# A change to a kernel

A Trainium2 kernel in raw Bass. Each change is traced through the code before it is run; then its result is given, and at the end why.

## The inputs

The reference program's inputs, by name, type and shape:

~~~text
L0_attn_x: float32 [16, 512, 128]
L0_attn_Wq: float32 [128, 128]
L0_attn_bq: float32 [128]
L0_attn_Wk: float32 [128, 128]
L0_attn_bk: float32 [128]
L0_attn_Wv: float32 [128, 128]
L0_attn_bv: float32 [128]
L0_attn_Wo: float32 [128, 128]
L0_attn_bo: float32 [128]
L0_ffn_gate_w: float32 [8, 128]
L0_ffn_w1: float32 [8, 512, 128]
L0_ffn_w2: float32 [8, 128, 512]
L0_ffn_w3: float32 [8, 512, 128]
~~~

## The kernel

This version passes the check below. Parts that the changes do not touch are left out, as marked.

~~~python
from contextlib import ExitStack
import numpy as np
import concourse.bass as bass
from concourse import mybir
P = 128
NB, L, D = 16, 512, 128
NH = 16
DK = D // NH
NT = NB * L
QC = L // P
HG = 4
NG = NH // HG
VW = 32
PARTS = 3
KR = PARTS * PARTS * DK
KPLANES = 2 * PARTS
MB = 3
MR = 2
E, F = 8, 512
FC = F // P
HALVES = 2
TK = HALVES * P
REGION = NT + TK
FULL = 2 * NT // TK - (E - 1)
TILES = FULL + (2 * NT - FULL * TK) // P + E - 1
ROUTED = NB - 3
FIRST = 2 * ROUTED * L // TK - (E - 1)
ROW = 132
SKIP = 1 << 20
IDLE = 24
EPS = 1e-5
JITTER2 = 0.02
SCALE = float(1.0 / np.sqrt(np.float32(DK)))
BIG = 3.0e38
def layer(nc, xT, x, wqT, wkT, wvT, woT, bq, bk, bv, bo, gateT, w1T, w3T, w2T, out):
    f32, bf16, i32 = mybir.dt.float32, mybir.dt.bfloat16, mybir.dt.int32
    ALU, ACT, AXX = mybir.AluOpType, mybir.ActivationFunctionType, mybir.AxisListType.X
    q_parts_d = nc.dram_tensor("q_parts_d", [2, PARTS, DK, NH * L], bf16).ap()
    k_parts_d = nc.dram_tensor("k_parts_d", [2, KPLANES, DK, NH * L], bf16).ap()
    y_d = nc.dram_tensor("y_d", [2 * NT, D], f32).ap()
    rows_d = nc.dram_tensor("rows_d", [E * REGION + E * TK, ROW], f32).ap()
# ... lines 42 to 45 left out
    with ctx:
        def sb(name, shape, dt=f32):
            return ctx.enter_context(nc.sbuf_tensor(name + "_sb", shape, dt))
        def sem(name):
            return ctx.enter_context(nc.semaphore(name))
        regions = [sb(f"region{n}", [P, E * F]) for n in range(4)]
        QS = [regions[n][:, :].bitcast(bf16).rearrange("p (h q) -> p h q", h=NH) for n in (0, 1)]
        KS = [regions[n][:, :].bitcast(bf16).rearrange("p (h q) -> p h q", h=NH) for n in (2, 3)]
        W1, W3, W2 = regions[0], regions[2], regions[1]
        pt_flat = [sb(f"probs{n}", [P, HG * QC * L]) for n in range(2)]
        PT = [t[:, :].rearrange("p (j c q) -> p j c q", j=HG, c=QC) for t in pt_flat]
# ... lines 57 to 68 left out
        upper = sb("upper", [P, P])
        ones = sb("ones", [P, P])
        maxima_sb = [sb(f"{n}_maxima", [P, MB, L], bf16) for n in "qk"]
        QM, KM = ([t[:, n, :] for n in range(MB)] for t in maxima_sb)
        full = [sb(f"full_{n}", [P, L]) for n in "qk"]
        qk_parts = [sb(f"{n}_parts", [P, PARTS, L], bf16) for n in "qk"]
        VE = [sb(f"values{n}", [P, QC, NH, VW]) for n in range(2)]
# ... lines 76 to 80 left out
        TN = sb("TN", [P, NG, L // VW, VW])
# ... lines 82 to 90 left out
        LL = sb("logits", [P, 2, QC, E])
# ... lines 92 to 96 left out
        H = sb("H", [P, 2, QC, E])
# ... lines 98 to 109 left out
        XE = [sb(f"sent{n}", [P, QC, 2, ROW]) for n in range(2)]
# ... lines 111 to 119 left out
        def table(words):
            first = table_at[0]
            table_at[0] += words
            return table_words[:, first:table_at[0]]
# ... lines 124 to 128 left out
        def psum(name, banks):
            return ctx.enter_context(nc.psum_tensor(name, [P, banks, L], f32))
        mx_ps = psum("mx_ps", HG)
        ring_ps = [psum(f"ring_ps{n}", 1) for n in range(3)]
        acc_ps = psum("acc_ps", 1)
        def carve(n, at, words):
            return pt_flat[n][:, at:at + words]
        RING, YRING = 6, 3
        values_flat = VE[0][:, :, :, :].rearrange("p c h v -> p (c h v)")
        XG = [values_flat[:, n * HALVES * ROW:(n + 1) * HALVES * ROW].rearrange("p (w r) -> p w r", w=HALVES)
              for n in range(RING)]
        parts_flat = [t[:, :, :].rearrange("p t q -> p (t q)").bitcast(f32) for t in qk_parts]
        XGT = [parts_flat[1][:, n * TK:(n + 1) * TK] for n in range(2)]
        XB = [QM[0].bitcast(f32), QM[1].bitcast(f32),
              values_flat[:, RING * HALVES * ROW:RING * HALVES * ROW + TK], parts_flat[1][:, 2 * TK:3 * TK]]
        BRING = len(XB)
        at = 0
        SG = [carve(0, at + n * FC * TK, FC * TK).rearrange("p (c q) -> p c q", c=FC) for n in range(2)]
        at += 2 * FC * TK
        HH = [carve(0, at + n * FC * TK, FC * TK).rearrange("p (c q) -> p c q", c=FC) for n in range(2)]
        at += 2 * FC * TK
        YO = [carve(0, at + n * TK, TK).rearrange("p (w d) -> p w d", w=HALVES) for n in range(YRING)]
# ... lines 151 to 153 left out
        def tile_by_expert(first, last):
            words = (last - first) * E
            return [parts_flat[0][0:1, n * words:(n + 1) * words].rearrange("p (t e) -> p t e", e=E) for n in range(2)]
        FRING, RRING = 6, 4
        def carve3(n):
            return carve(1, n * L, L).rearrange("p (c d) -> p c d", c=QC)
        Y0, Y1 = ([carve3(FRING * k + n) for n in range(FRING)] for k in range(2))
        RES = [carve3(2 * FRING + n) for n in range(RRING)]
# ... lines 162 to 189 left out
        s_xg = [sem(f"xg_loaded{n}") for n in range(RING)]
        s_xb_in = [sem(f"row_blocks_loaded{n}") for n in range(BRING)]
        s_turned, s_xgt_ready, s_xgt = sem("rows_turned"), sem("xgt_ready"), sem("xgt_drained")
        s_up, s_lin, s_silu, s_h = sem("up_ready"), sem("lin_ready"), sem("silu_done"), sem("h_done")
# ... lines 194 to 201 left out
        UNITS, STEPS = NB * NG, 2 * QC
        PERIODS = range(-3 * NG, NB * NG)
        def is_unit(u):
            return 0 <= u < UNITS
        def is_seq(b):
            return 0 <= b < NB
        BEHIND = {(0, 3): ("k1", 2), (1, 3): ("v0", 1), (1, 5): ("v1", 1), (1, 7): ("px", -2),
                  (2, 5): ("wo0", -1), (2, 7): ("wo1", -1), (3, 3): ("q0", 3), (3, 5): ("q1", 3), (3, 7): ("k0", 3)}
        ONCE = {(-2 * NG, 4): ("gc", 0), (-2 * NG + 1, 0): ("gw", 0)}
        ROUTE = {(0, 0): range(0, 3), (0, 2): range(3, 6), (0, 4): range(6, 9), (1, 0): range(9, 10), (1, 4): range(10, 13),
# ... lines 212 to 230 left out
        TAIL_RING = {(1, 1): ("px", NB - 2), (5, 0): ("wo0", NB - 1), (5, 1): ("wo1", NB - 1),
                     (15, 1): ("px", NB - 1)}
        TAIL = ring_count
# ... lines 234 to 236 left out
        def half(name):
            return slice(L // 2 * int(name[1]), L // 2 * (int(name[1]) + 1))
        def bank_of(n):
            return ring_ps[n % 3 if n < TAIL else 2][:, 0, :]
        def qk_loaded(u):
            return s_qk_loaded[u % (2 * NG)], UNIT_LOADS * (u // (2 * NG) + 1)
        def maxima_in(u):
            return s_maxima_in[u % MB], MAXIMA_LOADS * (u // MB + 1)
        def stored(b, which):
            return s_parts_stored[which], STORES[which] * (b + 1)
        def score_rows(t, g):
            return t[0:KR, HG * g:HG * (g + 1), :]
        def score_queries(b, g):
            return q_parts_d[b % 2, :, :, HG * g * L:HG * (g + 1) * L].rearrange("t d q -> (t d) q")\
                .unsqueeze(1).to_broadcast([PARTS * DK, PARTS, HG * L])
        def score_keys(b, g):
            first = k_parts_d[b % 2, 1:1 + PARTS, :, HG * g * L:HG * (g + 1) * L]
            return bass.AP(first.tensor, first.offset, [[NH * L, PARTS * DK], [DK * NH * L, PARTS], [1, HG * L]])
        def maxima_rows(t, u, j):
            return t[u % MB][VW * j:VW * (j + 1), :]
        def maxima_queries(u, j):
            b, h = u // NG, HG * (u % NG) + j
            return q_parts_d[b % 2, 0:2, :, h * L:(h + 1) * L].rearrange("t d q -> (t d) q")\
                .unsqueeze(1).to_broadcast([2 * DK, 2, L])
        def maxima_keys(u, j):
            b, h = u // NG, HG * (u % NG) + j
            first = k_parts_d[b % 2, 0:2, :, h * L:(h + 1) * L]
            return bass.AP(first.tensor, first.offset, [[NH * L, 2 * DK], [DK * NH * L, 2], [1, L]])
        def split_no(b, which):
            return 2 * b + which - (b > 0)
        def split_done(b, which):
            return (s_k0_split, 1) if (b, which) == (0, 1) else (s_split, split_no(b, which) + 1)
        def halves(t):
            return HALVES if t < FULL else 1
        def rows_in(t):
            return s_xg[t % RING], 16 * (t // RING + 1)
        def blocks_in(t):
            return s_xb_in[t % BRING], 16 * (P // VW) * (t // BRING + 1)
        def rows_out(t):
            return s_y_out[t % YRING], 16 * sum(halves(n) for n in range(t % YRING, t + 1, YRING))
        def is_tile(t):
            return 0 <= t < TILES
        SPARE, SENT = 16, 16 * 2 * QC
        NORM, LN, RT, SENT_STEPS, OFFS = 8, 2 * QC, 20, QC + 3, QC + 1
        block = ctx.enter_context(nc.Block())
        @block.sync
        def _(sp):
            def load_xT(b):
                if is_seq(b - 2):
                    sp.wait_ge(s_ring_ready, ring_at["v1", b - 2] + 1)
                sp.dma_start(xT_sb[b % 2][:, :], xT[:, b * L:(b + 1) * L]).then_inc(s_xT[b % 2], 16)
            load_xT(0)
            for dst, src in ((wq_sb, wqT), (wk_sb, wkT)):
                sp.dma_start(dst[:, :], src).then_inc(s_weights_qk, 16)
            for dst, src in ((wvg_sb[:, 0:D], wvT), (gate_sb[:, :], gateT)):
                sp.dma_start(dst, src).then_inc(s_weights, 16)
            for j in range(HG):
                sp.dma_start(wo_sb[VW * j:VW * (j + 1), :],
                             woT.rearrange("(g j d) n -> j g d n", j=HG, d=DK)[j]).then_inc(s_weights, 16)
            sp.dma_start(bv_sb[:, :], bv.to_broadcast([P, D])).then_inc(s_weights, 16)
            sp.dma_start(bo_sb[:, :], bo.to_broadcast([P, D])).then_inc(s_weights, 16)
            def load_x(b):
                if is_seq(b - 1):
                    sp.wait_ge(s_ysum, b)
                sp.dma_start(x_sb[:, :, :], x_b[b]).then_inc(s_x, 16)
            def store_parts(b, which):
                sp.wait_ge(*split_done(b, which))
                if is_seq(b - 2):
                    for g in range(NG):
                        sp.wait_ge(*qk_loaded(NG * (b - 2) + g))
                def by_head(planes):
                    return planes.rearrange("t d (h q) -> (d h) t q", q=L)
                if which == 0:
                    sp.dma_start(by_head(q_parts_d[b % 2]), qk_parts[0][:, :, :]).then_inc(s_parts_stored[0], 16)
                else:
                    for n, (i, j) in enumerate(((0, 1), (0, 2), (1, 0))):
                        parts = qk_parts[1][:, i:j + 1:j - i, :] if i < j else qk_parts[1][:, i::-1, :]
                        sp.dma_start(by_head(k_parts_d[b % 2, 2 * n:2 * n + 2]), parts).then_inc(s_parts_stored[1], 16)
            def load_maxima(u):
                b, g = divmod(u, NG)
                if g == 0:
                    for which in range(2):
                        sp.wait_ge(*stored(b, which))
                if u >= MB:
                    sp.wait_ge(s_mx_ready, QC * (u - MB + 1))
                s_loaded = maxima_in(u)[0]
                for j in range(HG):
                    if u >= MB:
                        sp.dma_start(maxima_rows(QM, u, j), maxima_queries(u, j)).then_inc(s_loaded, 16)
                    sp.dma_start(maxima_rows(KM, u, j), maxima_keys(u, j)).then_inc(s_loaded, 16)
            def load_qk(u):
                b, g = divmod(u, NG)
                if g == 0:
                    for which in range(2):
                        sp.wait_ge(*stored(b, which))
                if is_unit(u - 2 * NG):
                    sp.wait_ge(s_ring_ready, ring_at["st", u - 2 * NG, 15] + 1)
                else:
                    sp.wait_ge(s_ones, b % 2 + 1)
                s_loaded = qk_loaded(u)[0]
                if b > 0:
                    sp.dma_start(score_rows(QS[b % 2], g), score_queries(b, g)).then_inc(s_loaded, 16)
                sp.dma_start(score_rows(KS[b % 2], g), score_keys(b, g)).then_inc(s_loaded, 16)
            def move_negmax(u):
                b, g = divmod(u, NG)
                sp.wait_ge(s_m_split, u + 1)
                for t in range(MR):
                    sp.dma_start(QS[b % 2][KR + t:KR + t + 1, HG * g:HG * (g + 1), :]
                                 .rearrange("o h (c q) -> o (h c) q", c=QC),
                                 negmax_parts[u % 2][:, t, :]).then_inc(s_m_loaded[u % 2], 16)
            def load_weights(u, s_loaded, *weights):
                sp.wait_ge(s_ring_ready, ring_at["st", u, 15] + 1)
                words = slice(E * F // NG * (u % NG), E * F // NG * (u % NG + 1))
                for dst, src in weights:
                    sp.dma_start(dst[:, words], src[:, words]).then_inc(s_loaded, 16)
            for p in PERIODS:
                b, g = divmod(p, NG)
                if is_unit(p + 1):
                    move_negmax(p + 1)
                if g == 1 and is_seq(b - 1):
                    load_x(b - 1)
                if g == 1:
                    if is_seq(b + 2):
                        store_parts(b + 2, 0)
                    if b + 2 == 0:
                        store_parts(0, 1)
                if g == 2 and 2 < b + 3 < NB:
                    load_xT(b + 3)
                if g == 3 and 0 < b + 2 < NB:
                    store_parts(b + 2, 1)
                if (b, g) in ((-2, 2), (-1, 0)):
                    load_xT(b + 3)
                if 0 <= p + 6 < MB:
                    load_maxima(p + 6)
                if is_unit(p + 5):
                    load_qk(p + 5)
                if p + 4 >= MB and is_unit(p + 4):
                    load_maxima(p + 4)
                if UNITS - 2 * NG < p <= UNITS - NG:
                    load_weights(p - 1, s_w13, (W1, w1T), (W3, w3T))
                elif p > UNITS - NG:
                    load_weights(p - 1, s_w2, (W2, w2T))
            def pad_end(e):
                sp.wait_ge(s_ends, 1)
                end = sp.value_load(end_i[0:1, e:e + 1], min_val=0, max_val=E * REGION - TK)
                sp.dma_start(rows_d[bass.ds(end, P), :], padrow[:, :]).then_inc(s_pad, 16)
            load_x(NB - 1)
            sp.wait_ge(s_scattered, SPARE + SENT * ROUTED)
            sp.wait_ge(s_tab_done, 1)
            sp.wait_ge(s_pv_ready, UNITS - NG)
            sp.wait_ge(s_mx_ready, QC * UNITS)
            def first_row(t):
                return sp.value_load(row0_i[0:1, t:t + 1], min_val=0, max_val=E * REGION + (E - 1) * TK)
            def load_blocks(t):
                if t >= BRING:
                    sp.wait_ge(s_turned, t - BRING + 1)
                elif t == BRING - 1:
                    sp.wait_ge(*stored(NB - 1, 1))
                row = first_row(t)
                for i in range(P // VW):
                    sp.dma_start(XB[t % BRING][VW * i:VW * (i + 1), :].rearrange("s (j r) -> s j r", r=VW),
                                 rows_d[bass.ds(row, TK), VW * i:VW * (i + 1)].rearrange("(j s) r -> s j r", s=VW))\
                      .then_inc(s_xb_in[t % BRING], 16)
            def load_rows(t):
                if t >= RING:
                    sp.wait_ge(*rows_out(t - RING))
                row = first_row(t)
                sp.dma_start(XG[t % RING][:, 0:halves(t), :], rows_d[bass.ds(row, P * halves(t)), :]
                             .rearrange("(w p) r -> p w r", p=P)).then_inc(s_xg[t % RING], 16)
            for t in range(TILES):
                if t == BRING:
                    load_weights(UNITS - 1, s_w2, (W2, w2T))
                elif RING + 21 <= t < RING + 21 + E:
                    pad_end(t - RING - 21)
                elif t == FIRST:
                    sp.wait_ge(s_scattered, SPARE + SENT * NB)
                    sp.wait_ge(s_pad, 16 * E)
                    sp.wait_ge(s_tab_done, 3)
                if t < FULL:
                    load_blocks(t)
                for n in range(t - 2 if t <= FULL else t, t - 1 if t < FULL else t + 1):
                    if is_tile(n):
                        load_rows(n)
            for t in range(TILES - YRING, TILES):
                sp.wait_ge(*rows_out(t))
            sp.wait_ge(s_pv_ready, UNITS)
            def final_load(b):
                if b >= FRING:
                    sp.wait_ge(s_f_sum, b - FRING + 1)
                for s, rows in enumerate((Y0, Y1)):
                    sp.dma_start(rows[b % FRING], y_f[s, b]).then_inc(s_f_in[b % FRING], 16)
            def final_store(b):
                sp.wait_ge(s_f_norm, b + 1)
                sp.dma_start(out_f[b], RES[b % RRING]).then_inc(s_f_stored[b % RRING], 16)
            for b in range(FRING):
                final_load(b)
            for b in range(NB + 3):
                if b + FRING < NB:
                    final_load(b + FRING)
                if b >= 3:
                    final_store(b - 3)
            for b in range(NB - RRING, NB):
                sp.wait_ge(s_f_stored[b % RRING], 16 * (b // RRING + 1))
        @block.tensor
        def _(pe):
            def ring_bank(*what):
                n = ring_at[what]
                if n >= 3:
                    pe.wait_ge(s_ring_done, n - 2 if n < TAIL else n)
                return bank_of(n)
            def maxima(u, c):
                n = QC * u + c
                if n >= 1:
                    pe.wait_ge(s_mx_done, n)
                if c == 0:
                    pe.wait_ge(*maxima_in(u))
                q, k = QM[u % MB], KM[u % MB]
                for j in range(HG):
                    rows = slice(VW * j, VW * (j + 1))
                    last = nc.tensor.matmul(mx_ps[:, j, :], q[rows, P * c:P * (c + 1)], k[rows, :], start=True, stop=True)
                last.then_inc(s_mx_ready, 1)
            def scores(u, i):
                b, g = divmod(u, NG)
                h, c = HG * g + i // QC, i % QC
                bank = ring_bank("st", u, i)
                if i == 0:
                    pe.wait_ge(*qk_loaded(u))
                    pe.wait_ge(s_m_loaded[u % 2], 16 * MR * (u // 2 + 1))
                nc.tensor.matmul(bank, KS[b % 2][0:KR + MR, h, P * c:P * (c + 1)],
                                 QS[b % 2][0:KR + MR, h, :], start=True, stop=True).then_inc(s_ring_ready, 1)
            def values(u, c):
                b, g = divmod(u, NG)
                if c == 0:
                    if u > 0:
                        pe.wait_ge(s_acc_drained, u)
                    pe.wait_ge(s_v_step, 3 * (b + 1))
                pe.wait_ge(s_ring_done, ring_at["st", u, (HG - 1) * QC + c] + 1)
                for j in range(HG):
                    last = nc.tensor.matmul(acc_ps[VW * j:VW * (j + 1), 0, :], VE[b % 2][:, c, HG * g + j, :],
                                            PT[u % 2][:, j, c, :], start=(c == 0), stop=(c == QC - 1))
                if c == QC - 1:
                    last.then_inc(s_pv_ready, 1)
            def negmax_to_rows(u):
                bank = ring_bank("mT", u)
                pe.wait_ge(s_mx_done, QC * (u + 1))
                nc.tensor.transpose(bank[0:HG * QC, 0:P], rowmax[u % 2][:, :], ident[:, :])\
                  .then_inc(s_ring_ready, 1)
            def behind(name, b):
                bank = ring_bank(name, b)
                if name in ("q0", "q1", "k0", "k1"):
                    if name == "q0":
                        pe.wait_ge(s_xT[b % 2], 16 * (b // 2 + 1))
                    last = nc.tensor.matmul(bank[:, 0:L // 2], (wq_sb if name[0] == "q" else wk_sb)[:, :],
                                            xT_sb[b % 2][:, half(name)], start=True, stop=True)
                elif name == "gc":
                    pe.wait_ge(s_weights, s_weights_last)
                    pe.wait_ge(s_const, 1)
                    pe.wait_ge(s_woh, 1)
                    nc.tensor.matmul(bank[:, 0:E], centre[:, :], gate_sb[:, :], start=True, stop=True)
                    nc.tensor.transpose(bank[:, P:2 * P], wog_sb[:, 0:D], ident[:, :])
                    last = nc.tensor.transpose(bank[:, 2 * P:3 * P], bo_sb[:, :], ident[:, :])
                elif name == "gw":
                    pe.wait_ge(s_ring_done, ring_at["gc", b] + 1)
                    for n in range(2):
                        last = nc.tensor.matmul(bank[:, E * n:E * (n + 1)], ysum[:, n, :], wvg_sb[:, D:D + E],
                                                start=True, stop=True)
                elif name in ("v0", "v1"):
                    for i in range(QC // 2):
                        c = QC // 2 * int(name[1:]) + i
                        last = nc.tensor.matmul(bank[:, (D + E) * i:(D + E) * (i + 1)], xT_sb[b % 2][:, P * c:P * (c + 1)],
                                                wvg_sb[:, :], start=True, stop=True)
                elif name in ("wo0", "wo1"):
                    pe.wait_ge(s_at, b + 1)
                    if b == 0:
                        pe.wait_ge(s_ring_done, ring_at["gw", 0] + 1)
                    for i in range(QC // 2):
                        c = QC // 2 * int(name[2:]) + i
                        last = nc.tensor.matmul(bank[:, (D + E) * i:(D + E) * (i + 1)], attnT[:, P * c:P * (c + 1)],
                                                wog_sb[:, :], start=True, stop=True)
                elif name == "px":
                    pe.wait_ge(s_rt, RT * b + 12)
                    nc.tensor.matmul(bank[:, 0:QC * E], upper[:, :], Hs[:, :, :], start=True, stop=True)
                    last = nc.tensor.matmul(bank[:, QC * E:2 * QC * E], ones[:, :], Hs[:, :, :],
                                            start=True, stop=True)
                last.then_inc(s_ring_ready, 1)
            pe.wait_ge(s_weights_qk, s_weights_qk_last)
            for p in PERIODS:
                b, g = divmod(p, NG)
                for k in range(STEPS):
                    c = k // 2
                    if k % 2 == 0 and is_unit(p + 2):
                        maxima(p + 2, c)
                        if p + 2 in (0, 1):
                            for n in range(8):
                                nc.tensor.matmul(acc_ps[:, 0, :], QM[p + 2][:, 0:P], KM[p + 2][:, :], start=True, stop=True)
                    if is_unit(p):
                        scores(p, 2 * k)
                    if k % 2 == 1 and is_unit(p - 1):
                        values(p - 1, c)
                    if is_unit(p):
                        scores(p, 2 * k + 1)
                    if k == 1 and is_unit(p + 1):
                        negmax_to_rows(p + 1)
                    if (p, k) in ONCE:
                        behind(*ONCE[p, k])
                    if (g, k) in BEHIND:
                        name, off = BEHIND[g, k]
                        if is_seq(b + off):
                            behind(name, b + off)
            def small_tile_in(t):
                pe.wait_ge(*rows_in(t))
                for w in range(halves(t)):
                    last = nc.tensor.transpose(xgt_ps[:, TK * (t % 2) + P * w:TK * (t % 2) + P * (w + 1)],
                                               XG[t % RING][:, w, 0:P], ident[:, :])
                last.then_inc(s_xgt_ready, 1)
            def tile_up(t):
                if t < FULL:
                    pe.wait_ge(s_turned, t + 1)
                else:
                    pe.wait_ge(s_xgt, t - FULL + 1)
                pe.wait_ge(s_w_copied, 2 * t + 1)
                if t >= 1:
                    pe.wait_ge(s_silu, t)
                for c in range(FC):
                    n = P * halves(t)
                    last = nc.tensor.matmul(up_ps[:, c, 0:n], W1T[t % 2][:, P * c:P * (c + 1)], XGT[t % 2][:, 0:n],
                                            start=True, stop=True)
                last.then_inc(s_up, 1)
            def tile_lin(t):
                pe.wait_ge(s_w_copied, 2 * t + 2)
                if t >= 1:
                    pe.wait_ge(s_h, t)
                for c in range(FC):
                    n = P * halves(t)
                    last = nc.tensor.matmul(lin_ps[:, c, 0:n], W3T[t % 2][:, P * c:P * (c + 1)], XGT[t % 2][:, 0:n],
                                            start=True, stop=True)
                last.then_inc(s_lin, 1)
            def tile_down(t):
                if t == 0:
                    pe.wait_ge(s_tab_done, 1)
                    pe.wait_ge(s_ring_done, TAIL)
                if t == FIRST:
                    pe.wait_ge(s_tab_done, 3)
                expert = pe.value_load(woff_i[0:1, t:t + 1], min_val=0, max_val=(E - 1) * F)
                if t == 0:
                    pe.wait_ge(s_w2, 16 * NG)
                pe.wait_ge(s_h, t + 1)
                if t >= 2:
                    pe.wait_ge(s_y, t - 1)
                for w in range(halves(t)):
                    at = TK * (t % 2) + D * w
                    for c in range(FC):
                        last = nc.tensor.matmul(y_ps[:, at:at + D], HH[t % 2][:, c, P * w:P * (w + 1)],
                                                W2[:, bass.ds(expert + c * D, D)], start=(c == 0), stop=(c == FC - 1))
                last.then_inc(s_y_ready, 1)
            def beside(t, place):
                if t == 0:
                    for c in (0, 1) if place == 0 else (2, 3):
                        values(UNITS - 1, c)
                if (t, place) in TAIL_RING:
                    behind(*TAIL_RING[t, place])
            pe.wait_ge(s_mx_done, QC * UNITS)
            for t in range(TILES + 1):
                if is_tile(t):
                    tile_up(t)
                beside(t, 0)
                if FULL <= t + 1 < TILES:
                    small_tile_in(t + 1)
                if is_tile(t - 1):
                    tile_down(t - 1)
                if is_tile(t):
                    tile_lin(t)
                beside(t, 1)
            for n in range(IDLE):
                nc.tensor.matmul(acc_ps[:, 0, :], KS[1][:, 0, 0:P], KS[1][:, 0, :], start=True, stop=True)
            for b in range(NB):
                pe.wait_ge(s_f_in[b % FRING], 16 * 2 * (b // FRING + 1))
                if b >= 4:
                    pe.wait_ge(s_f_norm, b - 3)
                for n, part in enumerate((Y0, Y1)):
                    last = nc.tensor.matmul(sum_ps[b % 4], ident[:, :], part[b % FRING].rearrange("p c d -> p (c d)"),
                                            start=(n == 0), stop=(n == 1))
                last.then_inc(s_f_sum, 1)
        @block.scalar
        def _(act):
            for dst, src in ((bq_sb, bq), (bk_sb, bk)):
                nc.scalar.dma_start(dst[:, :], src).then_inc(s_biases_qk, 16)
            act.wait_ge(s_pool_const, 1)
            nc.scalar.activation(warm[:, :], ones[:, 0:1], ACT.Identity).then_inc(s_warm, 1)
            act.wait_ge(s_biases_qk, 16 * 2)
            def ring_bank(*what):
                act.wait_ge(s_ring_ready, ring_at[what] + 1)
                return bank_of(ring_at[what])
            def exp_chunk(u, i):
                if i == 0 and u >= 2:
                    act.wait_ge(s_pv_ready, u - 1)
                nc.scalar.activation(PT[u % 2][:, i // QC, i % QC, :], ring_bank("st", u, i),
                                     ACT.Exp, scale=SCALE).then_inc(s_ring_done, 1)
            def negmax_rows(u):
                if u >= 2:
                    act.wait_ge(s_m_split, u - 1)
                nc.scalar.activation(negmax[u % 2][:, :], ring_bank("mT", u)[0:HG * QC, 0:P], ACT.Copy)\
                  .then_inc(s_ring_done, 1)
            def behind(name, b):
                if name == "gc":
                    act.wait_ge(s_weights, s_weights_last)
                    nc.scalar.activation(wog_sb[:, 0:D], wo_sb[:, :], ACT.Copy, scale=0.5).then_inc(s_woh, 1)
                bank = ring_bank(name, b)
                if name in ("q0", "q1", "k0", "k1"):
                    which = int(name[0] == "k")
                    if b > 0:
                        act.wait_ge(*split_done(b - 1, which))
                    done = nc.scalar.activation(full[which][:, half(name)], bank[:, 0:L // 2], ACT.Identity,
                                                bias=(bq_sb, bk_sb)[which][:, 0:1])
                elif name == "gc":
                    nc.scalar.activation(wvg_sb[:, D:D + E], bank[:, 0:E], ACT.Copy)
                    done = nc.scalar.activation(ysum[:, 0:2, :], bank[:, P:3 * P].rearrange("p (n d) -> p n d", n=2), ACT.Copy)
                elif name == "gw":
                    nc.scalar.activation(wog_sb[:, D:D + E], bank[:, 0:E], ACT.Copy)
                    done = nc.scalar.activation(bog_sb[:, :], bank[:, E:2 * E], ACT.Copy)
                elif name in ("v0", "v1"):
                    chunks = slice(QC // 2 * int(name[1:]), QC // 2 * (int(name[1:]) + 1))
                    if b == 0:
                        act.wait_ge(s_const_dve, 10)
                    if b >= 2:
# ... lines 662 to 679 left out
            def load_first_queries(u):
                act.wait_ge(*stored(0, 0))
                act.wait_ge(s_ones, 1)
                if u < MB:
                    for j in range(HG):
                        nc.scalar.dma_start(maxima_rows(QM, u, j), maxima_queries(u, j)).then_inc(maxima_in(u)[0], 16)
                nc.scalar.dma_start(score_rows(QS[0], u), score_queries(0, u)).then_inc(qk_loaded(u)[0], 16)
            def magnitudes(b):
                act.wait_ge(s_logits, b + 1)
                if b > 0:
                    act.wait_ge(s_rt, RT * b)
                nc.scalar.activation(mags[:, :, :], LL[:, 0, :, :], ACT.Abs).then_inc(s_mags, 1)
            def routing_exp(b):
                act.wait_ge(s_rt, RT * b + 8)
                nc.scalar.activation(expd[:, :, :, :], dist[:, :, :, :], ACT.Exp, scale=-1.0).then_inc(s_expd, 1)
            def normed_rows(b, c):
                if c == 0:
                    act.wait_ge(s_rstd, 4 * (b + 1))
                nc.scalar.activation(XE[b % 2][:, c, 0, 0:D], ysum[:, c, :], ACT.Identity, scale=rstd[:, c:c + 1],
                                     bias=shift[:, c:c + 1]).then_inc(s_sent_step, 1)
            def copy_weights(t):
                if t >= 2:
                    act.wait_ge(s_lin, t - 1)
                if t == FIRST:
                    act.wait_ge(s_tab_done, 3)
                expert = act.value_load(woff_i[0:1, t:t + 1], min_val=0, max_val=(E - 1) * F)
                for to, held in ((W1T, W1), (W3T, W3)):
                    nc.scalar.activation(to[t % 2], held[:, bass.ds(expert, F)], ACT.Copy, scale=2.0)\
                      .then_inc(s_w_copied, 1)
# ... lines 709 to 739 left out
            def small_tile_in(t):
                act.wait_ge(s_xgt_ready, t - FULL + 1)
                n = P * halves(t)
                nc.scalar.activation(XGT[t % 2][:, 0:n], xgt_ps[:, TK * (t % 2):TK * (t % 2) + n], ACT.Copy)\
                  .then_inc(s_xgt, 1)
# ... lines 745 to 776 left out
        def _(dve):
            V = nc.vector
            step_of = [0]
            def cst(ins):
                step_of[0] += 1
                ins.then_inc(s_const_dve, 1)
                dve.wait_ge(s_const_dve, step_of[0])
            two_ones = float(np.array([0x3F803F80], np.uint32).view(np.float32)[0])
            V.memset(regions[2][64:P, :], two_ones).then_inc(s_ones, 1)
            def clear(n):
                cst(V.memset(VE[n][:, :, :, :], 0.0))
                cst(V.memset(VE[n][:, :, :, 2 * DK], 1.0))
                cst(V.memset(VE[n][:, :, :, 2 * DK + 1], 1.0))
                cst(V.tensor_scalar(VE[n][:, 0, :, 2 * DK + 1], VE[n][:, 0, :, 2 * DK + 1], notkey0[:, 0:1],
                                    None, ALU.mult))
                cst(V.memset(XE[n][:, :, :, :], 0.0))
# ... lines 793 to 805 left out
            def maxima(u, c):
                n = QC * u + c
                if c == 0 and u >= 2:
                    dve.wait_ge(s_ring_ready, ring_at["mT", u - 2] + 1)
                dve.wait_ge(s_mx_ready, n + 1)
                V.tensor_reduce(rowmax[u % 2][:, :].rearrange("p (j c) -> p j c", c=QC)[:, :, c], mx_ps[:, :, :], axis=AXX,
                                op=ALU.max, negate=True).then_inc(s_mx_done, 1)
            def sums_by_query(u):
                b, g = divmod(u, NG)
                if g == 0 and b > 0:
                    dve.wait_ge(s_norm, NORM * (b - 1) + 7)
                dve.wait_ge(s_pv_ready, u + 1)
                V.transpose(TN[:, g, :, :].rearrange("p c v -> p (c v)"), acc_ps[:, 0, :]).then_inc(s_acc_drained, 1)
            SUMS = TN[:, :, :, :].rearrange("p g c v -> p (g c) v")
            def second_sums(b):
                dve.wait_ge(s_acc_drained, NG * (b + 1))
                dve.wait_ge(s_norm, NORM * b)
                V.scalar_tensor_tensor(out=recips[:, 1, :], in0=SUMS[:, :, 2 * DK], scalar=1e-9, in1=SUMS[:, :, 2 * DK + 1],
                                       op0=ALU.mult, op1=ALU.max).then_inc(s_norm, 1)
            def reciprocals(b):
                dve.wait_ge(s_norm, NORM * b + 2)
                V.reciprocal(recips[:, 0, :], recips[:, 0, :]).then_inc(s_norm, 1)
            def attn_to_rows(b):
                dve.wait_ge(s_norm, NORM * (b + 1))
                if b > 0:
                    dve.wait_ge(s_ring_ready, ring_at["wo1", b - 1] + 1)
                V.transpose(attnT[:, :], attn[:, :, :, :].rearrange("p c g d -> p (c g d)")).then_inc(s_at, 1)
            def ln_stats(b, chunks):
                dve.wait_ge(s_ysum, b + 1)
                for c in chunks:
                    V.bn_stats(stats[:, c, :], ysum[:, c, :]).then_inc(s_ln, 1)
            def ln_moments(b, chunks):
                if b > 0:
                    dve.wait_ge(s_rstd, 4 * b)
                for c in chunks:
                    dve.wait_ge(s_ln, LN * b + c + QC)
                    V.bn_aggr(meanvar[:, c, :], stats[:, c, :]).then_inc(s_ln, 1)
            H1, H2 = H[:, 0, :, :], H[:, 1, :, :]
            L1, L2 = LL[:, 0, :, :], LL[:, 1, :, :]
            def per_chunk(x):
                return x.unsqueeze(2).to_broadcast([P, QC, E])
            def per_choice(x):
                return x.unsqueeze(1).to_broadcast([P, 2, QC, E])
            def route(rb, step):
                par = rb % 2
                def rt(n):
                    dve.wait_ge(s_rt, RT * rb + n)
# ... lines 853 to 910 left out
            def tb(ins):
                step_of_tab[0] += 1
                ins.then_inc(s_tab, 1)
                dve.wait_ge(s_tab, step_of_tab[0])
            def whole_tiles(n, rows):
                tb(V.tensor_copy(tabi[:, :], n))
                tb(V.tensor_scalar(tabi[:, :], tabi[:, :], rows.bit_length() - 1, None, ALU.logical_shift_right))
                tb(V.tensor_copy(tiles, tabi[:, :]))
            def running_sum():
                of, into = padded[:, 0, :], padded[:, 1, :]
                tb(V.tensor_copy(of[:, E:2 * E], tiles))
                for shift in (1, 2):
                    tb(V.tensor_tensor(into[:, E:2 * E], of[:, E:2 * E], of[:, E - shift:2 * E - shift], ALU.add))
                    of, into = into, of
                tb(V.tensor_tensor(cum, of[:, E:2 * E], of[:, E - 4:2 * E - 4], ALU.add))
            def tile_places(first, last):
                ge, gn = tile_by_expert(first, last)
                which = slice(first, last)
                def by_tile(x):
                    return x.unsqueeze(1).to_broadcast([1, last - first, E])
                tb(V.tensor_scalar(move, tiles, -1.0, None, ALU.mult))
                tb(V.tensor_tensor(move, move, start, ALU.subtract))
                tb(V.tensor_tensor(move[:, 0:E - 1], move[:, 0:E - 1], start[:, 1:E], ALU.add))
                tb(V.tensor_tensor(ge, tile_no[:, 0:last - first].unsqueeze(2).to_broadcast([1, last - first, E]),
                                   by_tile(cum), ALU.is_ge))
                tb(V.tensor_reduce(expert[:, which], ge, axis=AXX, op=ALU.add))
            def tile_steps(first, last):
                ge, gn = tile_by_expert(first, last)
                no = tile_step[:, 0:last - first]
                tb(V.tensor_tensor(gn, ge, move.unsqueeze(1).to_broadcast([1, last - first, E]), ALU.mult))
                tb(V.tensor_reduce(no, gn, axis=AXX, op=ALU.add))
            def tile_rows(first, last, rows):
                which = slice(first, last)
                no = tile_step[:, 0:last - first]
                tb(V.tensor_tensor(no, tile_no[:, 0:last - first], no, ALU.add))
                tb(V.tensor_tensor(no, no, start[:, 0:1].to_broadcast([1, last - first]), ALU.add))
                tb(V.tensor_scalar(row0[:, which], expert[:, which], float(REGION), None, ALU.mult))
                tb(V.scalar_tensor_tensor(out=row0[:, which], in0=no, scalar=float(rows), in1=row0[:, which],
                                          op0=ALU.mult, op1=ALU.add))
                tb(V.tensor_copy(row0_i[:, which], row0[:, which]))
                tb(V.tensor_scalar(woff[:, which], expert[:, which], float(E - 1), float(F), ALU.min, ALU.mult))
                V.tensor_copy(woff_i[:, which], woff[:, which]).then_inc(s_tab_done, 1)
            def take(n):
                tb(V.tensor_scalar(upto, cum, float(n), None, ALU.min))
                tb(V.tensor_tensor(upto[:, 1:E], upto[:, 1:E], cum[:, 0:E - 1], ALU.subtract))
                tb(V.tensor_scalar(upto, upto, 0.0, None, ALU.max))
                tb(V.tensor_tensor(taken, taken, upto, ALU.add))
            def first_tables():
                dve.wait_ge(*stored(NB - 1, 0))
                dve.wait_ge(s_offs, OFFS * ROUTED + 1)
                tb(V.memset(padded[:, :, :], 0.0))
                tb(V.memset(taken, 0.0))
                tb(V.memset(start, 0.0))
                tb(V.tensor_tensor(cnt, offs[0:1, 0, :], eoff[0:1, :], ALU.subtract))
                whole_tiles(cnt, TK)
                running_sum()
                tile_places(0, FIRST)
            def full_by_expert():
                tb(V.tensor_tensor(cnt, offs[0:1, QC, :], eoff[0:1, :], ALU.subtract))
                whole_tiles(cnt, TK)
                tb(V.tensor_tensor(tiles, tiles, taken, ALU.subtract))
                tb(V.tensor_copy(start, taken))
                running_sum()
            def rest_by_expert():
                tb(V.tensor_scalar_add(cnt, cnt, float(P - 1)))
                whole_tiles(cnt, P)
                tb(V.tensor_scalar(start, taken, float(HALVES), None, ALU.mult))
                tb(V.tensor_tensor(tiles, tiles, start, ALU.subtract))
                running_sum()
            LAST_ROUTES = ((UNITS - 2, 4), (UNITS - 1, 0))
# ... lines 981 to 1059 left out
            def turn_rows(t):
                dve.wait_ge(*blocks_in(t))
                if t == 0:
                    dve.wait_ge(*stored(NB - 1, 1))
                if t >= 2:
                    dve.wait_ge(s_lin, t - 1)
                V.transpose(XGT[t % 2][:, :], XB[t % BRING]).then_inc(s_turned, 1)
            turn_rows(0)
            for t in range(TILES + 1):
# ... lines 1069 to 1107 left out
        def _(pool):
            G = nc.gpsimd
            step_of = [0]
            def cst(ins):
                step_of[0] += 1
                ins.then_inc(s_pool_const, 1)
                pool.wait_ge(s_pool_const, step_of[0])
            cst(G.memset(ones[:, :], 1.0))
            cst(G.affine_select(out=ident[:, :], in_=ones[:, :], compare_op=ALU.is_equal, fill=0.0, base=0,
                                pattern=[[-1, P]], channel_multiplier=1))
            cst(G.affine_select(out=upper[:, :], in_=ones[:, :], compare_op=ALU.is_gt, fill=0.0, base=0,
                                pattern=[[1, P]], channel_multiplier=-1))
            cst(G.tensor_scalar(centre[:, :], ident[:, :], -1.0 / D, 2.0, ALU.add, ALU.mult))
            cst(G.memset(minushalf[:, :], -0.5))
            cst(G.iota(rev[:, :, :], pattern=[[0, QC], [-1, E]], base=E, channel_multiplier=0,
                       allow_small_or_imprecise_dtypes=True))
            cst(G.iota(eoff[:, :], pattern=[[REGION // 64, E]], base=0, channel_multiplier=0,
                       allow_small_or_imprecise_dtypes=True))
            cst(G.tensor_scalar(eoff[:, :], eoff[:, :], 64.0, None, ALU.mult))
            cst(G.iota(partition[:, :], pattern=[[0, 1]], base=0, channel_multiplier=1,
                       allow_small_or_imprecise_dtypes=True))
            cst(G.tensor_scalar(notkey0[:, :], partition[:, :], 0.0, None, ALU.is_gt))
            cst(G.iota(dest[:, :, :], pattern=[[NT, 2], [P, QC]], base=0, channel_multiplier=1,
                       allow_small_or_imprecise_dtypes=True))
            cst(G.iota(tile_no[:, :], pattern=[[1, TILES]], base=0, channel_multiplier=0,
                       allow_small_or_imprecise_dtypes=True))
            cst(G.memset(padrow[:, :], 0.0))
            cst(G.memset(padrow[:, D:D + 1].bitcast(i32), SKIP))
            G.memset(rank[:, :], 0.0).then_inc(s_const, 1)
            def split_negmax(u):
                pool.wait_ge(s_ring_done, ring_at["mT", u] + 1)
                if u >= 2:
                    pool.wait_ge(s_m_loaded[u % 2], 16 * MR * (u // 2))
                G.tensor_copy(negmax_parts[u % 2][:, 0, :], negmax[u % 2][:, :]).then_inc(s_m_split_step, 1)
                pool.wait_ge(s_m_split_step, u + 1)
                G.tensor_tensor(negmax_parts[u % 2][:, 1, :], negmax[u % 2][:, :], negmax_parts[u % 2][:, 0, :],
                                ALU.subtract).then_inc(s_m_split, 1)
            def split_lead(b, which):
                n = split_no(b, which)
                exact, parts = full[which], qk_parts[which]
                pool.wait_ge(s_ring_done, ring_at[("q1", "k1")[which], b] + 1)
                if b > 0:
                    pool.wait_ge(*stored(b - 1, which))
                G.tensor_copy(parts[:, 0, :], exact[:, :]).then_inc(s_split_step, 1)
                pool.wait_ge(s_split_step, 3 * n + 1)
                G.tensor_tensor(exact[:, :], exact[:, :], parts[:, 0, :], ALU.subtract).then_inc(s_split_step, 1)
            def split_rest(b, which):
                n = split_no(b, which)
                exact, parts = full[which], qk_parts[which]
                pool.wait_ge(s_split_step, 3 * n + 2)
                G.tensor_copy(parts[:, 1, :], exact[:, :]).then_inc(s_split_step, 1)
                pool.wait_ge(s_split_step, 3 * n + 3)
                G.tensor_tensor(parts[:, 2, :], exact[:, :], parts[:, 1, :], ALU.subtract).then_inc(s_split, 1)
            def values_with_bias(b):
                VEb = VE[b % 2]
                pool.wait_ge(s_ring_done, ring_at["v1", b] + 1)
                if b == 0:
                    pool.wait_ge(s_weights, s_weights_last)
                G.tensor_tensor(VEb[:, :, :, 0:DK], VEb[:, :, :, DK:2 * DK],
                                bv_sb[:, :].rearrange("p (h d) -> p h d", h=NH).unsqueeze(1)
                                           .to_broadcast([P, QC, NH, DK]), ALU.add).then_inc(s_v_step, 1)
            def values_without_key0(b):
                VEb = VE[b % 2]
                pool.wait_ge(s_v_step, 3 * b + 1)
                G.tensor_scalar(VEb[:, 0, :, DK:2 * DK], VEb[:, 0, :, 0:DK], notkey0[:, 0:1], None,
                                ALU.mult).then_inc(s_v_step, 1)
                G.tensor_copy(VEb[:, 1:QC, :, DK:2 * DK], VEb[:, 1:QC, :, 0:DK]).then_inc(s_v_step, 1)
            SUMS = TN[:, :, :, :].rearrange("p g c v -> p (g c) v")
            z = SUMS[:, :, 2 * DK]
            product, second, inverse2 = (recips[:, n, :] for n in range(3))
            def by_head(t):
                return t[:, :, :, :].rearrange("p g c d -> p (g c) d")
            def per_head(n):
                return recips[:, n, :].unsqueeze(2).to_broadcast([P, NG * L // VW, DK])
            def product_of_sums(b):
                pool.wait_ge(s_norm, NORM * b + 1)
                G.tensor_tensor(product, second, z, ALU.mult).then_inc(s_norm, 1)
            def normalise_second(b):
                pool.wait_ge(s_norm, NORM * b + 3)
                G.tensor_tensor(inverse2, product, z, ALU.mult).then_inc(s_norm, 1)
                pool.wait_ge(s_norm, NORM * b + 4)
                G.tensor_tensor(product, product, second, ALU.mult).then_inc(s_norm, 1)
                G.tensor_tensor(by_head(T2), SUMS[:, :, DK:2 * DK], per_head(2), ALU.mult).then_inc(s_norm, 1)
            def normalise_first(b):
                pool.wait_ge(s_norm, NORM * b + 6)
                G.tensor_tensor(by_head(T1), SUMS[:, :, 0:DK], per_head(0), ALU.mult).then_inc(s_norm, 1)
            def normalised_sum(b):
                pool.wait_ge(s_norm, NORM * b + 7)
                if b > 0:
                    pool.wait_ge(s_at, b)
                G.tensor_tensor(attn[:, :, :, :].rearrange("p c g d -> p g c d"), T1[:, :, :, :], T2[:, :, :, :],
                                ALU.add).then_inc(s_norm, 1)
            def add_bo(b):
                pool.wait_ge(s_x, 16 * (b + 1))
                if b == 0:
                    pool.wait_ge(s_weights, s_weights_last)
                G.tensor_tensor(x_sb[:, :, :], x_sb[:, :, :],
                                bo_sb[:, :].unsqueeze(1).to_broadcast([P, QC, D]), ALU.add).then_inc(s_xb, 1)
            def residual(b):
                pool.wait_ge(s_ring_done, ring_at["wo1", b] + 1)
                if b > 0:
                    pool.wait_ge(s_logits, b)
                G.tensor_tensor(pregate[:, :, :], attn_out[:, :, D:D + E], xgate[b % 3][:, :, :], ALU.add)\
                 .then_inc(s_pre, 1)
                pool.wait_ge(s_xb, b + 1)
                if b > 0:
                    pool.wait_ge(s_sent_step, SENT_STEPS * b)
                G.tensor_tensor(ysum[:, :, :], attn_out[:, :, 0:D], x_sb[:, :, :], ALU.add).then_inc(s_ysum, 1)
# ... lines 1216 to 1237 left out
            def finish_sent(b):
                first, second = XE[b % 2][:, :, 0, 0:D], XE[b % 2][:, :, 1, 0:D]
                pool.wait_ge(s_sent_step, SENT_STEPS * b + QC)
                G.tensor_copy(second, first).then_inc(s_sent_step, 1)
                G.tensor_copy(XE[b % 2][:, :, :, D].bitcast(i32).rearrange("p c s -> p s c"), dest[:, :, :])\
                 .then_inc(s_sent_step, 1)
                pool.wait_ge(s_sent_step, SENT_STEPS * b + QC + 2)
                G.tensor_scalar(dest[:, :, :], dest[:, :, :], float(L), None, ALU.add).then_inc(s_sent_step, 1)
            def count_rows(b):
                pool.wait_ge(s_ring_done, ring_at["px", b] + 1)
                if b > 0:
                    pool.wait_ge(s_rt, RT * (b - 1) + 18)
                if b == ROUTED + 1:
                    pool.wait_ge(s_tab_done, 1)
                if b > 0:
                    pool.wait_ge(s_offs, OFFS * b)
                G.tensor_copy(offs[:, 0, :], offs[:, QC, :] if b > 0 else eoff[:, :]).then_inc(s_offs, 1)
                for c in range(QC):
                    pool.wait_ge(s_offs, OFFS * b + 1 + c)
                    G.tensor_tensor(offs[:, c + 1, :], offs[:, c, :], prefix[:, 1, c, :], ALU.add).then_inc(s_offs, 1)
            def scatter(b, s, chunks=range(QC)):
                pool.wait_ge(s_rt, RT * (b + 1))
                pool.wait_ge(s_sent_step, SENT_STEPS * (b + 1))
                for c in chunks:
                    G.indirect_dma_start(rows_d, bass.IndirectOffsetOnAxis(ap=pos[b % 2][:, s, c:c + 1], axis=0),
                                         XE[b % 2][:, c, s, :], None).then_inc(s_scattered, 16)
# ... lines 1264 to 1266 left out
            def beside_reduction(p, w):
                if is_unit(p + 2):
                    pool.wait_ge(s_mx_ready, QC * (p + 2) + w + 1)
            def chunk(n):
                return n // QC, range(n % QC, n % QC + 1)
            def scatter_chunk(b, n):
                if is_seq(b):
                    scatter(b, *chunk(n))
# ... lines 1275 to 1387 left out
_SHAPES = {
# ... lines 1389 to 1392 left out
def kernel(**inputs):
# ... lines 1394 to 1397 left out
    def by_element(t):
        return t.reshape(NH, DK, -1).swapaxes(0, 1).reshape(t.shape)
# ... lines 1400 to 1412 left out
    args = [nc.dram_tensor(k, list(_SHAPES[k]), mybir.dt.float32, kind="ExternalInput").ap() for k in _SHAPES]
    out = nc.dram_tensor("out", [NT, D], mybir.dt.float32, kind="ExternalOutput").ap()
# ... lines 1415 to 1418 left out
~~~

## The check

Each version is built for the chip and then run in the instruction-level simulator with its race detector on. The run must end, and the outputs must be finite and agree with the reference within bounds. A version can fail by a data race, a semaphore race, a deadlock, NaN or inf, wrong values, a read of memory that it has not written, or a refusal by the build. The simulator fills memory that was never written with NaN and refuses most reads of bytes that still belong to an earlier tile.

## Change 1, to the kernel above

~~~diff
--- before.py
+++ after.py
@@ -404,7 +404,7 @@
                 sp.dma_start(XG[t % RING][:, 0:halves(t), :], rows_d[bass.ds(row, P * halves(t)), :]
                              .rearrange("(w p) r -> p w r", p=P)).then_inc(s_xg[t % RING], 16)
             for t in range(TILES):
-                if t == BRING:
+                if t == 2:
                     load_weights(UNITS - 1, s_w2, (W2, w2T))
                 elif RING + 21 <= t < RING + 21 + E:
                     pad_end(t - RING - 21)
@@ -533,6 +533,10 @@
                         scores(p, 2 * k)
                     if k % 2 == 1 and is_unit(p - 1):
                         values(p - 1, c)
+                    if p == 0:
+                        for n in range(4):
+                            nc.tensor.matmul(acc_ps[:, 0, 0:2 * P], ones[:, 0:P // 2].bitcast(bf16), ones[:, :].bitcast(bf16),
+                                             start=True, stop=True)
                     if is_unit(p):
                         scores(p, 2 * k + 1)
                     if k == 1 and is_unit(p + 1):
~~~

### Trace

1. Hunk 1 (sync engine) changes `if t == BRING:` (BRING = len(XB) = 4) to `if t == 2:`. It moves the last `load_weights(UNITS - 1, s_w2, (W2, w2T))`, touching regions[1] (W2, also QS[1]), s_w2, and a wait on s_ring_ready. Hunk 2 (tensor engine) adds 4 matmuls per k at p == 0, between `values(p - 1, c)` and `scores(p, 2 * k + 1)`. They write acc_ps[:, 0, 0:256], read `ones` viewed as bf16, and touch no semaphore.

2. Does the new index collide with another arm of the elif chain? FULL = 16384/256 - 7 = 57, TILES = 57 + 14 + 7 = 78, FIRST = 26*512/256 - 7 = 45. pad_end holds t = 27..34, and FIRST is 45. t = 2 hits none, and the call still happens exactly once.

3. Is the W2 write still ordered after the readers of QS[1]? For u = 63 the words are 1024*3..4095, which are bf16 heads 12..15, the last unit's queries. The helper itself carries `sp.wait_ge(s_ring_ready, ring_at["st", u, 15] + 1)`. Matmuls complete in program order, so scores(63, 0..15) have finished reading. Earlier quarters u = 60, 61, 62 went out at p = 61, 62, 63 behind their own waits. The guard travels with the load.

4. s_w2 count: four quarters at 16 each make 64, and the only consumer printed is `pe.wait_ge(s_w2, 16 * NG)` = 64 in tile_down(0). Only the full total is tested, so an earlier last load creates no ambiguous partial value.

5. Can SP now block too early and close a cycle? SP issues load_blocks(0), then load_blocks(1), then waits for st(63,15), and only then load_blocks(2) and load_rows(0). Before, blocks 2 and 3 and rows 0 and 1 preceded that wait. The question is whether score 15 of unit 63 needs any of those.
PE reaches it inside `for p in PERIODS`. At p = 63 its waits are ring_done, qk_loaded(63), s_m_loaded, s_acc_drained, s_v_step.

6. Other engines' side: DVE turn_rows(0) needs block 0, which is already issued; turn_rows(1) needs block 1, likewise. turn_rows(2) has `dve.wait_ge(s_lin, t - 1)`, so it needs tile_lin(0), which PE runs only after leaving the periods. XG[0] feeds work of tile 0, also in the tail. Inside the tile loop, SP's wait on s_scattered for all NB sequences is at FIRST = 45 and the pads go out from 27, unchanged in relative place. ACT weight copies for t = 0 need s_w13, loaded at p = 57..60. Parts of the DVE, ACT and Pool tail loops are left out; nothing printed makes score 63 depend on block 2. No cycle appears.

7. load_blocks(2), (3) and load_rows(0) merely issue later. They keep their own guards (`stored(NB - 1, 1)` at t = 3), and XB[2] and XG in VE[0] are guarded by s_pv_ready >= 60 before the loop. That can only lose time.

8. Hunk 2 shapes: ones[:, 0:64] is 256 bytes per partition, giving [128, 128] bf16; ones[:, :] gives [128, 256] bf16. K = 128, M = 128, N = 256, output 256 fp32 = 1 KiB in one bank. Both operands are SBUF bf16, starting at aligned addresses. The bytes of fp32 1.0 split into bf16 0 and 1.0, so sums are finite. `bf16` is bound in `layer`.

9. Who writes `ones` before PE reads it? Pool does, through `cst(G.memset(ones[:, :], 1.0))`, followed by a Pool wait on s_pool_const. Much later comes `G.memset(rank[:, :], 0.0).then_inc(s_const, 1)`. PE performs `pe.wait_ge(s_const, 1)` in behind("gc"), at (p, k) = (-8, 4), through ONCE and with no is_seq test. p = 0 comes later on the same queue, so the memset is ordered; no printed line rewrites ones.

10. Does acc_ps hold something live at p = 0? values(-1) is excluded by is_unit, so the first values is unit 0 at p = 1, k = 1. The older warm-up writes sit at p = -2 and -1. The 32 new matmuls (k = 0..7) all precede values(0, 0) on PE.
The DVE's first read, sums_by_query(0), waits `s_pv_ready, u + 1` = 1, incremented by values(0, 3). No other engine is in that bank earlier in the printed lines.

11. Accumulation residue: values uses start=(c == 0) for each j, output quadrants 32j..32j+31, all 512 columns. The Trainium skill's page on PSUM says a first_mm clears the bank's bits for the written quadrants and overwrites, so the dummy sums vanish. Score banks are ring_ps, separate from acc_ps (4 + 3 + 1 = 8 banks), so no open group is cut.

12. No fault was found. The riskiest accesses are the new read of `ones`, closed by `pe.wait_ge(s_const, 1)` at p = -8, and the earlier W2 load, closed by its own st wait. The residual doubt lies in the unseen tail code of the other engines. The forecast is a pass.

Verdict before the run: it passes the check (chance of passing: 93 in 100).

### Result

The version passed the check.

## Why change 1 passed

A near version failed with a data race:

~~~text
RaceCondition: Single-core race (core 0)
READ(k_maxima_sb) without proper synchronization with prior op WRITE(k_maxima_sb) that updates maxima_operands_loaded0 to 160, but this READ only waited on maxima_operands_loaded0 >= 128. The prior op is SDMA packets on HWDGE queue of SP (qSPDynamicHW) engines 0,1,2,3,4,5,6,7,8,9,10,11,12,13,14,15 (#42 on engine 0).
Prior Instruction I-112 :  SP DMACopy out=[dt.bfloat16@k_maxima_sb_set:[[1536, 32], [1, 1], [1, 512]]] in=[dt.bfloat16@k_parts_d_set+6144:[[8192, 16], [65536, 2], [1, 512]]] queue=qSPDynamicHW mode=Copy oob_is_err=True cce_op=AluOpType.bypass single_packet=False ant_dge_precooked=False  update:S[maxima_operands_loaded0]+=16
[cut]
~~~

From that version to this one:

~~~diff
--- before.py
+++ after.py
@@ -535,6 +535,7 @@
                         values(p - 1, c)
                     if p == 0:
-                        for n in range(2):
-                            nc.tensor.matmul(acc_ps[:, 0, :], QM[0][:, 0:P], KM[0][:, :], start=True, stop=True)
+                        for n in range(4):
+                            nc.tensor.matmul(acc_ps[:, 0, 0:2 * P], ones[:, 0:P // 2].bitcast(bf16), ones[:, :].bitcast(bf16),
+                                             start=True, stop=True)
                     if is_unit(p):
                         scores(p, 2 * k + 1)
~~~

The new matmuls at `p == 0` are safe because their only operand is `ones`. Pool writes it once with `G.memset(ones[:, :], 1.0)`, and PE passes `pe.wait_ge(s_const, 1)` in `gc` at p = -8. No printed line writes it again. Their results land in `acc_ps` before `values(0, 0)`, whose `start=(c == 0)` discards them.

The near version read `QM[0]` and `KM[0]` there instead. `load_maxima(3)`, issued by SP at p = -1, refills slot 0 once `s_mx_ready` reaches 4. PE had waited only for unit 0's 128; its wait for 256 comes with `maxima(3, 0)` at p = 1. The message shows this: unit 3's first K load takes `maxima_operands_loaded0` to 160, while the read had waited for 128. The reading instruction is cut from the message, but the two versions differ only in the added matmuls, and the race is gone without their read of `KM[0]`, so the reader is the added matmul.

The older warm-up on `KM[0]` at p = -2 stands in the passing kernel too. SP's `move_negmax(0)`, ahead of `load_maxima(3)`, waits on `s_m_split`, which needs `negmax_to_rows(0)`, and PE issues that transpose after those matmuls.

The rule, from code and message: a read of a ring slot needs the wait for its current load, and must finish before the refill is released.

The trace in hindsight. The forecast was right. Step 9 decided it: it found the single writer of `ones` and the PE wait at (-8, 4). Steps 10 and 11 closed the bank that receives the sums: 32 matmuls, all before `values(0, 0)`. Step 6 and the closing doubt rested partly on left-out tail lines of the other engines; the pass settles that the earlier `load_weights(UNITS - 1, ...)` neither deadlocks nor races in the simulator. A run on a chip is not run.

To carry over. When filler matmuls are added at a new place in a pipelined loop, check that each operand slot has not already been released for refill there; a constant with one writer and an earlier wait on the same engine avoids that hazard.
